# A change to a kernel

A Trainium2 kernel in raw Bass. Each change is traced through the code before it is run; then its result is given, and at the end why.

## The inputs

From the reference program:

~~~python
kernel_name = 'mk_lm_tower_d1_tok_ids512_r4_62af30'
~~~

The reference program's inputs, by name, type and shape:

~~~text
x: int32 [8, 512]
L0_tok_W: float32 [128, 50257]
L0_attn_P: float32 [8, 128, 128]
L0_attn_Q: float32 [8, 128, 128]
L0_attn_gamma: float32 [128]
L0_attn_beta: float32 [128]
L0_attn_W1: float32 [256, 128]
L0_attn_b1: float32 [256]
L0_attn_W2: float32 [128, 256]
L0_attn_b2: float32 [128]
L0_attn_Wp: float32 [128, 128]
L0_attn_bp: float32 [128]
L0_ffn_gate_w: float32 [64, 128]
L0_ffn_w1: float32 [64, 128, 64]
L0_ffn_w3: float32 [64, 128, 64]
L0_ffn_w2: float32 [64, 64, 128]
L0_ffn_sw1: float32 [128, 128]
L0_ffn_sw3: float32 [128, 128]
L0_ffn_sw2: float32 [128, 128]
~~~

## The kernel

This version passes the check below. Parts that the changes do not touch are left out, as marked.

~~~python
from contextlib import ExitStack
import concourse.bass as bass
from concourse import mybir
from concourse.alu_op_type import AluOpType as ALU
ACT = mybir.ActivationFunctionType
AXES = mybir.AxisListType
F32 = mybir.dt.float32
F32R = mybir.dt.float32r
BF16 = mybir.dt.bfloat16
I32 = mybir.dt.int32
U32 = mybir.dt.uint32
P = 128
TOP_K = 2
CAP = 256
ROUTE_SCALE = 2.5
LN_EPS = 1e-5
PADDING_IDX = 0
# ... lines 18 to 47 stand in the diff
    TILES = NB * C
    H = qT.shape[1]
    E = gateT.shape[1]
    EH = ew2.shape[1]
    PAIRS = E // 2
# ... lines 53 to 59 stand in the diff
    xbuf_v = xbuf.rearrange("(q e p r) d -> q p e (r d)", e=2, p=P, r=2)
    ybuf_v = ybuf.rearrange("(q e p r) d -> q p e (r d)", e=2, p=P, r=2)
    ZW = 1024
    PLACES = 4
    xbuf_z = xbuf.rearrange("(z p r) d -> z p (r d)", p=P, r=ZW // D)
    NZ = SLOTS * D // (P * ZW)
    ctx = ExitStack()
    with ctx:
        def sb(name, shape, dt=F32):
            return ctx.enter_context(nc.sbuf_tensor(name, shape, dt))
        def sem(name):
            return ctx.enter_context(nc.semaphore(name))
# ... lines 72 to 94 left out
        stats1, mv1 = sb("stats1", [P, C, 6]), sb("mv1", [P, C, 2])
        var1, rstd1, shift1 = sb("var1", [P, C]), sb("rstd1", [P, C]), sb("shift1", [P, C])
        xn = sb("xn", [P, C, D])
        x_hi, x_lo = sb("x_hi", [P, C, D], F32R), sb("x_lo", [P, C, D], F32R)
        xt_hi, xt_lo = sb("xt_hi", [P, S], F32R), sb("xt_lo", [P, S], F32R)
# ... lines 100 to 102 left out
        qz_hi, qz_lo = sb("qz_hi", [P, H, S], F32R), sb("qz_lo", [P, H, S], F32R)
# ... lines 104 to 108 left out
        z0 = sb("z0", [P, C, D])
        zt = sb("zt", [P, S])
        m1 = sb("m1", [P, 2, S])
# ... lines 112 to 118 stand in the diff
        index2 = sb("index2", [P, TOP_K, C])
        chosen = sb("chosen", [P, TOP_K, C, E])
        chosen_pos = sb("chosen_pos", [P, TOP_K, C, E])
        either = sb("either", [P, C, E], BF16)
        seen, seen_new = sb("seen", [P, E], BF16), sb("seen_new", [P, E])
# ... lines 124 to 128 left out
        slot_out = sb("slot_out", [P, TOP_K * C], I32)
# ... lines 130 to 141 left out
        banks = [ctx.enter_context(nc.psum_tensor(f"bank{k}", [P, S], F32)) for k in range(8)]
# ... lines 143 to 151 left out
        p_hi_made, p_lo_made = sem("p_hi_made"), sem("p_lo_made")
# ... lines 153 to 159 left out
        ln1_stats, ln1_mean, ln1_var = sem("ln1_stats"), sem("ln1_mean"), sem("ln1_var")
        ln1_rstd, ln1_shift, xn_ready = sem("ln1_rstd"), sem("ln1_shift"), sem("xn_ready")
        x_hi_ready, x_split = sem("x_hi_ready"), sem("x_split")
        xt_ready = sem("xt_ready")
        front_full, front_hi, front_free = sem("front_full"), sem("front_hi"), sem("front_free")
        state_step, state_hi, state_split = sem("state_step"), sem("state_hi"), sem("state_split")
        masked = sem("scores_masked")
        full = {n: sem(f"{n}_full") for n in BACK}
        free = {n: sem(f"{n}_free") for n in BACK}
# ... lines 169 to 171 left out
        ln3_rstd, ln3_shift, xf_ready = sem("ln3_rstd"), sem("ln3_shift"), sem("xf_ready")
        top_found, index_found, index_float = sem("top_found"), sem("index_found"), sem("index_float")
# ... lines 174 to 180 stand in the diff
        w13_landed = [sem(f"w13_landed{k}") for k in range(PLACES)]
        w2_landed = [sem(f"w2_landed{k}") for k in range(PLACES)]
# ... lines 183 to 192 left out
        def wait(eng, s, value):
            if not (isinstance(value, int) and value <= 0):
                eng.wait_ge(s, value)
        def carried(eng):
            eng.sem_inc(wait_carried, 1)
# ... lines 198 to 200 left out
        def _(sp):
# ... lines 202 to 240 left out
        def _(pool):
# ... lines 242 to 254 left out
            def gather(i, c):
                if c == 0:
                    wait(pool, emb_landed, i * (16 * C))
                    pool.tensor_copy(ids_now[:], ids_sb[:, tile_slice(i)]).then_inc(ids_copied, 1)
                    pool.wait_ge(ids_copied, i + 1)
                    wait(pool, emb_masked, i * C)
                    carried(pool)
                pool.indirect_dma_start(
                    out=gathered[:, c, :], out_offset=None, in_=embed,
                    in_offset=bass.IndirectOffsetOnAxis(ap=ids_now[:, c:c + 1], axis=0)).then_inc(emb_landed, 16)
            def inverse_deviation(out_ap, var, var_ready, ready, n):
                pool.wait_ge(var_ready, n)
                pool.tensor_tensor(out_ap[:], var[:], minus_half[:], ALU.pow).then_inc(ready, 1)
            def begin_stream(i):
                pool.wait_ge(emb_masked, i * C + C)
                pool.tensor_tensor(stream[:, tile_slice(i), :], emb[:],
                                   bp_sb[:].unsqueeze(1).broadcast_to([P, C, D]), ALU.add).then_inc(stream_begun, 1)
            def x_low(i):
                pool.wait_ge(x_hi_ready, i + 1)
                pool.tensor_tensor(x_lo[:], xn[:], x_hi[:].bitcast(F32), ALU.subtract).then_inc(x_split, 1)
            def state_low(i):
# ... lines 276 to 313 stand in the diff
            inverse_deviation(rstd1, var1, ln1_var, ln1_rstd, 1)
# ... lines 315 to 328 stand in the diff
                pool.wait_ge(slot_copied, i + 1)
                carried(pool)
                for m in range(TOP_K * C):
                    pool.indirect_dma_start(
                        out=y_got[k][:, m, :], out_offset=None, in_=ybuf,
                        in_offset=bass.IndirectOffsetOnAxis(ap=slot_now[k][:, m:m + 1], axis=0)).then_inc(y_landed[k], 16)
# ... lines 335 to 343 left out
        def _(act):
            act.preload_act_table(ACT.Sigmoid)
            def embed_in(i):
                act.wait_ge(emb_landed, i * (16 * C) + 16 * C)
                wait(act, xn_ready, i * C)
                wait(act, stream_begun, i)
                for c in range(C):
                    act.activation(emb[:, c, :], gathered[:, c, :], ACT.Copy,
                                   scale=not_pad[:, bass.ds(i * C + c, 1)]).then_inc(emb_masked, 1)
            def normalise(i):
                act.wait_ge(ln1_shift, i + 1)
                wait(act, x_split, i)
                for c in range(C):
# ... lines 357 to 368 stand in the diff
                wait(act, free["Y"], i)
                act.copy(xt[:], banks[front_bank("T1")][:]).then_inc(xt_ready, 1)
            def ln_mid_apply(n):
                act.wait_ge(ln2_shift, n)
                for c in range(C):
                    op = act.activation(z0[:, c, :], banks[back_bank("T2")][:, c * D:(c + 1) * D], ACT.Identity,
                                        scale=rstd2[:, c:c + 1], bias=shift2[:, c:c + 1])
                op.then_inc(free["T2"], 1)
            def gamma_beta(n):
                act.wait_ge(full["T3"], n)
                act.activation(zt[:], banks[back_bank("T3")][:], ACT.Identity, bias=beta_sb[:], scale=gamma_sb[:]).then_inc(free["T3"], 1)
            def relu(n, j):
                name = "W1a" if j == 0 else "W1b"
                act.wait_ge(full[name], n)
# ... lines 383 to 393 stand in the diff
            def gate_sigmoid(n):
                act.wait_ge(full["G"], n)
                act.activation(scores[:], banks[back_bank("G")][:, 0:C * E].rearrange("p (c e) -> p c e", e=E),
                               ACT.Sigmoid).then_inc(free["G"], 1)
            def shared_sigmoid(n):
# ... lines 399 to 415 stand in the diff
                            if behind:
                                gamma_beta(i)
# ... lines 418 to 444 stand in the diff
            batch(0, True, False)
            act.wait_ge(w_small, 16 * SMALL)
            with act.Fori(1, NB - 1) as i:
                batch(i, True, True)
            batch(NB - 1, False, True)
            ln_mid_apply(NB)
            gamma_beta(NB)
            relu(NB, 0)
            relu(NB, 1)
            ln_last_apply(NB, NB - 1)
# ... lines 455 to 460 stand in the diff
                act.activation(silu[k % 2][EH:P, :], banks[2 + k][0:EH, :], ACT.Silu).then_inc(silu_ready, 1)
            def y_out(q, k):
                act.wait_ge(y_full, q + 1)
                wait(act, y_stored[k], q * (16 // PLACES) - k * (16 // PLACES))
                act.activation(y_sb[k][:].rearrange("p e n -> p (e n)"), banks[6 + k % 2][:], ACT.Copy).then_inc(y_ready, 1)
            def y_store(q, k):
                act.wait_ge(y_ready, q + 1)
                act.dma_start(ybuf_v[bass.ds(q, 1)].rearrange("q p e n -> p (q e) n"), y_sb[k][:]).then_inc(y_stored[k], 16)
# ... lines 469 to 483 left out
            y_store(PAIRS - 1, PLACES - 1)
        @block.vector
# ... lines 486 to 494 stand in the diff
                for c in range(C):
                    dve.bn_stats(stats[:, c, :], source[:, c, :]).then_inc(s_stats, 1)
                dve.wait_ge(s_stats, n * C)
                carried(dve)
# ... lines 499 to 502 left out
            def shift(out_ap, mv, rstd, rstd_ready, ready, n):
                dve.wait_ge(rstd_ready, n)
                dve.scalar_tensor_tensor(out_ap[:], mv[:, :, 0], -1.0, rstd[:], ALU.mult, ALU.mult).then_inc(ready, 1)
            def ln_first(i):
                dve.wait_ge(emb_masked, i * C + C)
# ... lines 508 to 520 stand in the diff
                dve.tensor_tensor(state[:, 1, :], state[:, 0, :], b[:, D:2 * D], ALU.add).then_inc(state_step, 1)
                dve.wait_ge(state_step, i * 3 + 2)
                dve.tensor_tensor(state[:, 2, :], state[:, 1, :], b[:, 2 * D:3 * D], ALU.add).then_inc(state_step, 1)
                dve.wait_ge(state_step, i * 3 + 3)
                dve.sem_inc(front_free, 1)
            def residual(n):
                dve.wait_ge(full["Y"], n)
                dve.wait_ge(xt_ready, n)
                dve.tensor_tensor(vt[:], banks[back_bank("Y")][:], xt[:], ALU.add).then_inc(free["Y"], 1)
            def ln_mid(n):
                dve.wait_ge(full["T2"], n)
                v = banks[back_bank("T2")][:].rearrange("p (c d) -> p c d", d=D)
                mean_var(stats2, mv2, var2, v, ln2_stats, ln2_mean, ln2_var, n)
            def mlp_out(n):
                dve.wait_ge(full["W2"], n)
                dve.scalar_tensor_tensor(z2t[:], banks[back_bank("W2")][:], b2_sb[:], zt[:], ALU.add, ALU.add).then_inc(free["W2"], 1)
            def attn_out(n, i):
                dve.wait_ge(full["WP"], n)
                dve.wait_ge(stream_begun, n)
                h = stream[:, tile_slice(i), :]
                dve.tensor_tensor(h, banks[back_bank("WP")][:].rearrange("p (c d) -> p c d", d=D), h, ALU.add).then_inc(free["WP"], 1)
            def ln_last(n, i):
                dve.wait_ge(free["WP"], n)
                carried(dve)
                for c in range(C):
                    dve.bn_stats(stats3[:, c, :], stream[:, bass.ds(i * C + c, 1), :].rearrange("p a d -> p (a d)")).then_inc(ln3_stats, 1)
                dve.wait_ge(ln3_stats, n * C)
                carried(dve)
                for c in range(C):
                    dve.bn_aggr(mv3[:, c, :], stats3[:, c, :]).then_inc(ln3_mean, 1)
                dve.wait_ge(ln3_mean, n * C)
                dve.tensor_scalar(var3[:], mv3[:, :, 1], LN_EPS, None, ALU.add).then_inc(ln3_var, 1)
            def choose(n):
                dve.wait_ge(free["G"], n)
                carried(dve)
                for c in range(C):
                    dve.max(top8[:, c, :], scores[:, c, :]).then_inc(top_found, 1)
                dve.wait_ge(top_found, n * C)
                carried(dve)
                for c in range(C):
# ... lines 561 to 566 stand in the diff
                                  ALU.is_equal).then_inc(chosen_made, 1)
# ... lines 568 to 574 stand in the diff
                    op = dve.tensor_tensor(chosen_pos[:, k], before, chosen[:, k], ALU.mult)
                    op.then_inc(pos_made, 1)
                dve.sem_inc(free["C"], 1)
                dve.tensor_reduce(seen_new[:], either[:].rearrange("p c e -> p e c"), AXES.X, ALU.add).then_inc(seen_sum, 1)
                dve.wait_ge(pos_made, n * 3 - 1)
# ... lines 580 to 585 stand in the diff
                dve.wait_ge(kept_made, n * 2)
                dve.scalar_tensor_tensor(slot_f[:], index2[:], float(CAP), pos_in[:], ALU.mult, ALU.add).then_inc(slot_made, 1)
                dve.tensor_scalar(slot_drop[:], kept[:], -float(DROPPED), float(DROPPED), ALU.mult, ALU.add).then_inc(slot_made, 1)
                dve.wait_ge(slot_made, n * 2)
                dve.tensor_tensor(slot_out[:].rearrange("p (k c) -> p k c", c=C), slot_f[:], slot_drop[:], ALU.add).then_inc(slots_ready, 1)
                dve.tensor_copy(pair_slot[:, bass.ds(i, 1), :].rearrange("p b (k c) -> p (b k) c", c=C), slot_f[:])
                tops = top8[:, :, 0:TOP_K].rearrange("p c k -> p k c")
# ... lines 593 to 598 left out
                dve.tensor_tensor(weight[:], tops, top_inv[:].unsqueeze(1).broadcast_to([P, TOP_K, C]), ALU.mult).then_inc(weight_step, 1)
# ... lines 600 to 602 left out
            def shared_gate(n):
                dve.wait_ge(sig_ready, n)
                dve.tensor_tensor(gated[:], banks[back_bank("S1")][:], sig[:], ALU.mult).then_inc(free["S1"], 1)
                dve.wait_ge(free["S1"], n)
                dve.wait_ge(full["S3"], n)
                dve.tensor_tensor(hs[:], banks[back_bank("S3")][:], gated[:], ALU.mult).then_inc(free["S3"], 1)
            def shared_add(n, i):
# ... lines 610 to 675 stand in the diff
                wait(dve, gu_full, q - 1)
                dve.tensor_copy(rows_t[k % 2], banks[k % 2][:].rearrange("p (m s) -> p m s", s=P)).then_inc(rows_t_ready, 1)
            def hidden_of(q, k):
                dve.wait_ge(silu_ready, q + 1)
                wait(dve, y_full, q - 1)
                dve.tensor_tensor(hidden[k % 2][EH:P, :], banks[2 + k][EH:P, :], silu[k % 2][EH:P, :], ALU.mult).then_inc(hidden_ready, 1)
# ... lines 682 to 713 left out
        def _(pe):
            def product(out_ap, pairs, start=True, stop=True):
                last = None
                for n, (ah, al, bh, bl) in enumerate(pairs):
                    pe.matmul(out_ap, ah, bh, start=start and n == 0, stop=False)
                    pe.matmul(out_ap, ah, bl, start=False, stop=False)
# ... lines 720 to 731 stand in the diff
                    op = pe.transpose(dst[:, c * P:(c + 1) * P], src(c), identity[:])
                return op
            def t1(i):
                b = front_slot(i, "T1")
                pe.wait_ge(xn_ready, i * C + C)
                transposes(b, lambda c: xn[:, c, :]).then_inc(front_full, 1)
            def qz(i, h):
                b = front_slot(i, f"Q{h}")
                product(b[:], [(q_hi[:, h, :], q_lo[:, h, :], xt_hi[:], xt_lo[:])]).then_inc(front_full, 1)
            def outer(i):
# ... lines 742 to 745 left out
                op.then_inc(front_full, 1)
            def score(i, k):
                c, g = k // 2, k % 2
                b = front_slot(i, f"SC{k}")
                at = (slice(None), slice(HG * g, HG * g + HG), slice(c * P, (c + 1) * P))
                xs = slice(c * P, (c + 1) * P)
                product(b[:].rearrange("p (a b) -> p a b", b=P),
                        [(xt_hi[:, xs], xt_lo[:, xs], qz_hi[at], qz_lo[at])]).then_inc(front_full, 1)
            def weighted(i, k):
                c, g = k // 2, k % 2
                b = front_slot(i, f"U{k}")
                at = (slice(None), slice(HG * g, HG * g + HG), slice(c * P, (c + 1) * P))
                pe.wait_ge(masked, i * GROUPS + k + 1)
                pairs = [(x_hi[:, c, :], x_lo[:, c, :], sc_hi[:, k % 4], sc_lo[:, k % 4])]
                if c:
                    if k == 2:
                        pe.wait_ge(state_split, i + 1)
                    pairs.append((st_hi[:, c - 1, :], st_lo[:, c - 1, :], qz_hi[at], qz_lo[at]))
# ... lines 764 to 770 stand in the diff
                pe.wait_ge(free["Y"], n)
                transposes(b, lambda c: vt[:, c * P:(c + 1) * P]).then_inc(full["T2"], 1)
            def t3(n):
                b = back_slot(n, "T3")
                pe.wait_ge(free["T2"], n)
                transposes(b, lambda c: z0[:, c, :]).then_inc(full["T3"], 1)
            def mlp_in(n):
                pe.wait_ge(free["T3"], n)
# ... lines 779 to 781 left out
            def mlp_down(n):
                b = back_slot(n, "W2")
                pe.wait_ge(free["W1b"], n)
                pe.matmul(b[:], w2_sb[:, 0, :], m1[:, 0, :], start=True, stop=False)
                pe.matmul(b[:], w2_sb[:, 1, :], m1[:, 1, :], start=False, stop=True).then_inc(full["W2"], 1)
            def project(n):
# ... lines 788 to 791 left out
                op.then_inc(full["WP"], 1)
            def t4(n):
                b = back_slot(n, "T4")
                pe.wait_ge(xf_ready, n)
                transposes(b, lambda c: xf[:, c, :]).then_inc(full["T4"], 1)
            def gate(n):
                b = back_slot(n, "G")
                pe.wait_ge(free["T4"], n)
                for c in range(C):
                    op = pe.matmul(b[:, c * E:(c + 1) * E], xft[:, c * P:(c + 1) * P], gate_sb[:], start=True, stop=True)
                op.then_inc(full["G"], 1)
            def shared_in(n):
                for name, w in (("S1", sw1_sb), ("S3", sw3_sb)):
# ... lines 805 to 811 stand in the diff
                for c in range(C):
                    for before in range(c):
                        pe.matmul(b[:, c * E:(c + 1) * E], ones[:], either[:, before, :], start=False, stop=False)
                op = pe.matmul(b[:, 0:C * E], ones[:], seen[:].unsqueeze(1).broadcast_to([P, C, E]), start=False, stop=True)
# ... lines 816 to 843 stand in the diff
                for k in range(2, GROUPS):
                    score(i, k)
                    if behind:
                        if k == 2:
                            mlp_in(i)
                        if k == 3:
# ... lines 850 to 884 stand in the diff
                for m in range(4):
                    op = pe.transpose(banks[k % 2][:, m * P:(m + 1) * P],
                                      rows[k][:, m // 2, (m % 2) * D:(m % 2 + 1) * D], identity[:])
                op.then_inc(rows_t_full, 1)
            def gate_up(q, k):
                pe.wait_ge(rows_t_ready, q + 1)
                pe.wait_ge(w13_landed[k], q * (16 // PLACES) - k * (16 // PLACES) + 16)
                wait(pe, hidden_ready, q - (PLACES - 1))
# ... lines 893 to 896 left out
            def down(q, k):
                pe.wait_ge(hidden_ready, q + 1)
                pe.wait_ge(w2_landed[k], q * (16 // PLACES) - k * (16 // PLACES) + 16)
                wait(pe, y_ready, q - 1)
                for m in range(4):
                    op = pe.matmul(banks[6 + k % 2][:, m * D:(m + 1) * D], hidden[k % 2][EH:P, m * P:(m + 1) * P],
                                   w2e[k][EH:P, m // 2, :], start=True, stop=True)
                op.then_inc(y_full, 1)
            def expert_step(p, k):
                if not (isinstance(p, int) and p + 3 >= PAIRS):
                    rows_in(p + 3, (k + 3) % PLACES)
# ... lines 908 to 914 stand in the diff
            gate_up(1, 1)
            for p in range(PLACES):
                expert_step(p, p)
            with pe.Fori(1, PAIRS // PLACES - 1) as g:
# ... lines 919 to 922 left out
def kernel(**inputs):
# ... lines 924 to 929 left out
    e, _, eh = a["L0_ffn_w1"].shape
# ... lines 931 to 962 left out
~~~

## The check

Each version is built for the chip and then run in the instruction-level simulator with its race detector on. The run must end, and the outputs must be finite and agree with the reference within bounds. A version can fail by a data race, a semaphore race, a deadlock, NaN or inf, wrong values, a read of memory that it has not written, or a refusal by the build. The simulator fills memory that was never written with NaN and refuses most reads of bytes that still belong to an earlier tile.

## Change 1, to the kernel above

~~~diff
--- before.py
+++ after.py
@@ -18,30 +18,34 @@
 DROPPED = 1 << 20
 HEADS = 8
 GROUPS = 8
-FRONT = ["T1"] + [f"Q{_h}" for _h in range(HEADS)] + ["SC0", "X", "SC1"]
+FRONT = [f"Q{_h}" for _h in range(HEADS)] + ["SC0", "X", "SC1"]
 for _k in range(GROUPS - 2):
     FRONT += [f"SC{_k + 2}", f"U{_k}"]
-FRONT += ["U6", "U7"]
-BACK = ["Y", "T2", "T3", "W1a", "W1b", "W2", "WP", "T4", "G", "S1", "S3", "C", "SW2"]
+FRONT += ["U6", "T1", "U7"]
 NF = len(FRONT)
 FRONT_BANKS = 5
-BACK_BANKS = 3
 def front_bank(name):
     return FRONT.index(name) % FRONT_BANKS
-def front_before(name):
+def front_count(i, name):
+    if name == "T1":
+        return 1 if isinstance(i, int) and i == 0 else (i - 1) * NF + (FRONT.index("T1") + 2)
+    return i * NF + (FRONT.index(name) + 2 - (name == "U7" and isinstance(i, int) and i == LAST_BATCH))
+def front_before(i, name):
+    if name == "T1":
+        i = i - 1
     at = FRONT.index(name)
     if at >= FRONT_BANKS:
-        return at - FRONT_BANKS + 1
+        return i * NF + (at - FRONT_BANKS + 2)
     last = max(k for k in range(NF) if k % FRONT_BANKS == at)
-    return last + 1 - NF
+    return i * NF + (last + 2 - NF)
+LAST_BATCH = 7
+BACK = {
+    "Y": (0, "G", -1), "W1b": (0, "Y", 0), "WP": (0, "W1b", 0), "G": (0, "WP", 0),
+    "SW2": (1, "S3", 0), "T3": (1, "SW2", -1), "C": (1, "T3", 1), "T4": (1, "C", -1), "S3": (1, "T4", 0),
+    "T2": (2, "S1", -1), "W1a": (2, "T2", 0), "W2": (2, "W1a", 0), "S1": (2, "W2", 0),
+}
 def back_bank(name):
-    return FRONT_BANKS + BACK.index(name) % BACK_BANKS
-def back_before(name):
-    at = BACK.index(name)
-    if at >= BACK_BANKS:
-        return BACK[at - BACK_BANKS], False
-    last = max(k for k in range(len(BACK)) if k % BACK_BANKS == at)
-    return BACK[last], True
+    return FRONT_BANKS + BACK[name][0]
 def tower(nc, ids, embed, pT, qT, gamma, beta, w1T, b1, w2T, b2, wpT, bp, gateT, ew13, ew2, sw1, sw3, sw2, out):
     NB, S, D = out.shape
     C = S // P
@@ -53,7 +57,7 @@
     SLOTS = E * CAP
     HG = H // 2
     SCORE_SCALE = 1.0 / (H * float(D) ** 0.5)
-    assert D == P and C == 4 and H == HEADS and H * C // HG == GROUPS and CAP == 2 * P and EH == P // 2
+    assert NB == LAST_BATCH + 1 and D == P and C == 4 and H == HEADS and H * C // HG == GROUPS and CAP == 2 * P and EH == P // 2
     out_v = out.rearrange("b (c p) d -> b p c d", p=P)
     xbuf = nc.dram_tensor("expert_rows_in", (SLOTS, D), F32, kind="Internal").ap()
     ybuf = nc.dram_tensor("expert_rows_out", (SLOTS, D), F32, kind="Internal").ap()
@@ -112,7 +116,7 @@
         z2t = sb("z2t", [P, S])
         stats3, mv3 = sb("stats3", [P, C, 6]), sb("mv3", [P, C, 2])
         var3, rstd3, shift3 = sb("var3", [P, C]), sb("rstd3", [P, C]), sb("shift3", [P, C])
-        xf = sb("xf", [P, C, D])
+        xf, xf_send = sb("xf", [P, C, D]), sb("xf_send", [P, C, D])
         xft = sb("xft", [P, S])
         scores = sb("scores", [P, C, E])
         top8, index8 = sb("top8", [P, C, 8]), sb("index8", [P, C, 8], U32)
@@ -174,7 +178,7 @@
         chosen_made, either_made = sem("chosen_made"), sem("either_made")
         seen_sum, seen_made = sem("seen_sum"), sem("seen_made")
         pos_made, kept_made, slot_made = sem("pos_made"), sem("kept_made"), sem("slot_made")
-        slots_ready, rows_sent = sem("slots_ready"), sem("rows_sent")
+        slots_ready, send_ready, rows_sent = sem("slots_ready"), sem("send_ready"), sem("rows_sent")
         weight_step, weight_ready = sem("weight_step"), sem("weight_ready")
         sig_ready, gated_ready = sem("sig_ready"), sem("gated_ready")
         rows_landed = [sem(f"rows_landed{k}") for k in range(PLACES)]
@@ -276,38 +280,43 @@
                 pool.wait_ge(state_hi, i + 1)
                 pool.tensor_tensor(st_lo[:], state[:], st_hi[:].bitcast(F32), ALU.subtract).then_inc(state_split, 1)
             def mask(i, k):
-                pool.wait_ge(front_free, i * NF + FRONT.index(f"SC{k}") + 1)
+                pool.wait_ge(front_free, front_count(i, f"SC{k}"))
                 carried(pool)
                 pool.affine_select(out=sc_hi[:, k % 4], in_=sc_hi[:, k % 4].bitcast(F32), compare_op=ALU.is_ge,
                                    fill=0.0, base=0, pattern=[[0, HG], [1, P]], channel_multiplier=-1)
                 pool.affine_select(out=sc_lo[:, k % 4], in_=sc_lo[:, k % 4].bitcast(F32), compare_op=ALU.is_ge,
                                    fill=0.0, base=0, pattern=[[0, HG], [1, P]], channel_multiplier=-1).then_inc(masked, 1)
-            def dispatch(n):
-                pool.wait_ge(slots_ready, n)
-                carried(pool)
-                for m in range(TOP_K * C):
-                    pool.indirect_dma_start(
-                        out=xbuf, out_offset=bass.IndirectOffsetOnAxis(ap=slot_out[:, m:m + 1], axis=0),
-                        in_=xf[:, m % C, :], in_offset=None,
-                        bounds_check=SLOTS - 1, oob_is_err=False).then_inc(rows_sent, 16)
-            def batch(i, more, behind):
+            def dispatch(n, m):
+                if m == 0:
+                    pool.wait_ge(send_ready, n)
+                    pool.wait_ge(slots_ready, n)
+                    carried(pool)
+                pool.indirect_dma_start(
+                    out=xbuf, out_offset=bass.IndirectOffsetOnAxis(ap=slot_out[:, m:m + 1], axis=0),
+                    in_=xf_send[:, m % C, :], in_offset=None,
+                    bounds_check=SLOTS - 1, oob_is_err=False).then_inc(rows_sent, 16)
+            def batch(i, more, behind, routed):
+                if more:
+                    for c in range(C):
+                        gather(i + 1, c)
                 if behind:
                     inverse_deviation(rstd2, var2, ln2_var, ln2_rstd, i)
                 for k in range(GROUPS):
                     mask(i, k)
                     if k == 1:
                         state_low(i)
-                    if k < C and more:
-                        gather(i + 1, k)
+                    if k == 3 and more:
+                        inverse_deviation(rstd1, var1, ln1_var, ln1_rstd, i + 2)
                     if k == 4 and behind:
                         inverse_deviation(rstd3, var3, ln3_var, ln3_rstd, i)
-                    if k == 6 and more:
-                        inverse_deviation(rstd1, var1, ln1_var, ln1_rstd, i + 2)
+                    if k >= 3 and routed:
+                        dispatch(i - 1, k - 3)
                 if more:
                     begin_stream(i + 1)
                     x_low(i + 1)
-                if behind:
-                    dispatch(i)
+                if routed:
+                    for m in range(5, TOP_K * C):
+                        dispatch(i - 1, m)
             pool.wait_ge(w_ids, 16)
             for c in range(C):
                 gather(0, c)
@@ -315,14 +324,18 @@
             pool.wait_ge(w_bp, 16)
             begin_stream(0)
             x_low(0)
-            batch(0, True, False)
+            batch(0, True, False, False)
+            batch(1, True, True, False)
             pool.wait_ge(zero_filled, 16 * NZ)
-            with pool.Fori(1, NB - 1) as i:
-                batch(i, True, True)
-            batch(NB - 1, False, True)
+            with pool.Fori(2, NB - 1) as i:
+                batch(i, True, True, True)
+            batch(NB - 1, False, True, True)
             inverse_deviation(rstd2, var2, ln2_var, ln2_rstd, NB)
+            for m in range(TOP_K * C):
+                dispatch(NB - 1, m)
             inverse_deviation(rstd3, var3, ln3_var, ln3_rstd, NB)
-            dispatch(NB)
+            for m in range(TOP_K * C):
+                dispatch(NB, m)
             def fetch(i, k):
                 wait(pool, tiles_done, i - 1)
                 pool.tensor_copy(slot_now[k][:], pair_slot[:, bass.ds(i, 1), :].rearrange("p b m -> p (b m)")).then_inc(slot_copied, 1)
@@ -357,12 +370,13 @@
                     act.activation(xn[:, c, :], emb[:, c, :], ACT.Identity, scale=rstd1[:, c:c + 1],
                                    bias=shift1[:, c:c + 1]).then_inc(xn_ready, 1)
             def x_high(i):
-                wait(act, front_full, i * NF)
+                if not isinstance(i, int) or i > 0:
+                    act.wait_ge(front_full, front_count(i - 1, "U7"))
                 act.wait_ge(xn_ready, i * C + C)
                 act.copy(x_hi[:], xn[:]).then_inc(x_hi_ready, 1)
             def leading(i, name, dst, scale=1.0):
                 b = banks[front_bank(name)]
-                act.wait_ge(front_full, i * NF + FRONT.index(name) + 1)
+                act.wait_ge(front_full, front_count(i, name))
                 src = b[:] if len(dst.shape) == 2 else b[:].rearrange("p (a b) -> p a b", b=P)
                 act.activation(dst, src, ACT.Copy, scale=scale).then_inc(front_hi, 1)
             def keep_xt(i):
@@ -383,11 +397,15 @@
                 act.activation(m1[:, j, :], banks[back_bank(name)][:], ACT.Relu, bias=b1_sb[:, j:j + 1]).then_inc(free[name], 1)
             def ln_last_apply(n, i):
                 act.wait_ge(ln3_shift, n)
-                wait(act, rows_sent, (n - 1) * (16 * TOP_K * C))
+                wait(act, send_ready, n - 1)
                 for c in range(C):
                     op = act.activation(xf[:, c, :], stream[:, bass.ds(i * C + c, 1), :].rearrange("p a d -> p (a d)"),
                                         ACT.Identity, scale=rstd3[:, c:c + 1], bias=shift3[:, c:c + 1])
                 op.then_inc(xf_ready, 1)
+            def send_copy(n):
+                act.wait_ge(xf_ready, n)
+                wait(act, rows_sent, (n - 1) * (16 * TOP_K * C))
+                act.copy(xf_send[:], xf[:]).then_inc(send_ready, 1)
             def copy_xft(n):
                 act.wait_ge(full["T4"], n)
                 act.activation(xft[:], banks[back_bank("T4")][:], ACT.Copy).then_inc(free["T4"], 1)
@@ -399,17 +417,19 @@
                 act.wait_ge(full["S1"], n)
                 act.activation(sig[:], banks[back_bank("S1")][:], ACT.Sigmoid).then_inc(sig_ready, 1)
             def batch(i, more, behind):
-                leading(i, "T1", xt_hi[:])
-                leading(i, "Q0", qz_hi[:, 0, :], SCORE_SCALE)
-                keep_xt(i)
-                for name in FRONT[FRONT.index("Q1"):]:
+                for name in FRONT:
                     k = int(name[-1]) if name != "X" else 0
-                    if name.startswith("Q"):
+                    if name == "T1":
+                        if more:
+                            leading(i + 1, "T1", xt_hi[:])
+                    elif name.startswith("Q"):
                         leading(i, name, qz_hi[:, k, :], SCORE_SCALE)
-                        if name == "Q5" and behind:
-                            ln_mid_apply(i)
+                        if name == "Q0":
+                            keep_xt(i)
                     elif name.startswith("SC"):
                         leading(i, name, sc_hi[:, k % 4])
+                        if name == "SC0" and behind:
+                            ln_mid_apply(i)
                         if name == "SC1":
                             act.wait_ge(state_step, i * 3 + 3)
                             act.copy(st_hi[:], state[:]).then_inc(state_hi, 1)
@@ -418,27 +438,30 @@
                         if name == "SC2" and behind:
                             relu(i, 0)
                             relu(i, 1)
-                        if name == "SC5" and more:
+                        if name == "SC3" and more:
                             embed_in(i + 1)
                         if name == "SC6" and behind:
                             ln_last_apply(i, i - 1)
-                        if name == "SC7" and behind:
-                            copy_xft(i)
                     elif name.startswith("U"):
                         c, g = k // 2, k % 2
                         leading(i, name, ut_hi[:, HG * g:HG * g + HG, c * P:(c + 1) * P])
+                        if name == "U4" and more:
+                            normalise(i + 1)
                         if name == "U5" and behind:
+                            copy_xft(i)
+                        if name == "U7" and behind:
                             gate_sigmoid(i)
                             shared_sigmoid(i)
-                        if name == "U6" and more:
-                            normalise(i + 1)
                 if more:
                     x_high(i + 1)
+                if behind:
+                    send_copy(i)
             act.wait_ge(pad_made, 1)
             embed_in(0)
             act.wait_ge(w_q, 16)
             act.copy(q_hi[:], raw_q[:]).then_inc(q_hi_made, 1)
             normalise(0)
+            leading(0, "T1", xt_hi[:])
             x_high(0)
             act.wait_ge(w_p, 16)
             act.copy(p_hi[:], raw_p[:]).then_inc(p_hi_made, 1)
@@ -455,6 +478,7 @@
             copy_xft(NB)
             gate_sigmoid(NB)
             shared_sigmoid(NB)
+            send_copy(NB)
             def silu_of(q, k):
                 act.wait_ge(gu_full, q + 1)
                 wait(act, hidden_ready, q - 1)
@@ -486,9 +510,6 @@
         def _(dve):
             dve.wait_ge(w_ids, 16)
             dve.tensor_scalar(not_pad[:], ids_sb[:], float(PADDING_IDX), None, ALU.not_equal).then_inc(pad_made, 1)
-            for name in BACK:
-                if name in [back_before(x)[0] for x in BACK if back_before(x)[1]]:
-                    dve.sem_inc(free[name], 1)
             dve.sem_inc(seen_made, 1)
             def mean_var(stats, mv, var, source, s_stats, s_mean, s_var, n):
                 carried(dve)
@@ -508,13 +529,18 @@
                 mean_var(stats1, mv1, var1, emb, ln1_stats, ln1_mean, ln1_var, i + 1)
             def rest(i, name, hi, lo, scale=1.0):
                 b = banks[front_bank(name)]
-                at = FRONT.index(name)
-                dve.wait_ge(front_hi, i * (NF - 1) + (at + 1 if at < FRONT.index("X") else at))
+                count = front_count(i, name)
+                after_x = FRONT.index(name) > FRONT.index("X")
+                if name == "T1":
+                    count = count - i if isinstance(i, int) else (i - 1) * (NF - 1) + (FRONT.index("T1") + 1)
+                else:
+                    count = i * (NF - 1) + (count - i * NF if isinstance(i, int) else FRONT.index(name) + 2) - after_x
+                dve.wait_ge(front_hi, count)
                 src = b[:] if len(hi.shape) == 2 else b[:].rearrange("p (a b) -> p a b", b=P)
                 dve.scalar_tensor_tensor(lo, src, scale, hi.bitcast(F32), ALU.mult, ALU.subtract).then_inc(front_free, 1)
             def states(i):
                 b = banks[front_bank("X")]
-                dve.wait_ge(front_full, i * NF + FRONT.index("X") + 1)
+                dve.wait_ge(front_full, front_count(i, "X"))
                 wait(dve, state_split, i)
                 dve.tensor_copy(state[:, 0, :], b[:, 0:D]).then_inc(state_step, 1)
                 dve.wait_ge(state_step, i * 3 + 1)
@@ -561,6 +587,7 @@
                     dve.max_index(index8[:, c, :], top8[:, c, :], scores[:, c, :]).then_inc(index_found, 1)
                 dve.wait_ge(index_found, n * C)
                 dve.tensor_copy(index2[:], index8[:, :, 0:TOP_K].rearrange("p c k -> p k c")).then_inc(index_float, 1)
+            def choose_either(n):
                 dve.wait_ge(index_float, n)
                 dve.tensor_tensor(chosen[:], index2[:].unsqueeze(3).broadcast_to([P, TOP_K, C, E]),
                                   expert_iota[:].unsqueeze(1).unsqueeze(1).broadcast_to([P, TOP_K, C, E]),
@@ -568,7 +595,7 @@
                 dve.wait_ge(chosen_made, n)
                 dve.tensor_tensor(either[:], chosen[:, 0], chosen[:, 1], ALU.add).then_inc(either_made, 1)
                 dve.wait_ge(either_made, n)
-            def route(n, i):
+            def route(n):
                 dve.wait_ge(full["C"], n)
                 before = banks[back_bank("C")][:, 0:C * E].rearrange("p (c e) -> p c e", e=E)
                 for k in range(TOP_K):
@@ -580,6 +607,7 @@
                 dve.tensor_reduce(pos[:], chosen_pos[:], AXES.X, ALU.add).then_inc(pos_made, 1)
                 dve.wait_ge(seen_sum, n)
                 dve.tensor_tensor(seen[:], seen[:], seen_new[:], ALU.add).then_inc(seen_made, 1)
+            def slots(n, i):
                 dve.wait_ge(pos_made, n * 3)
                 dve.tensor_scalar(kept[:], pos[:], float(CAP), None, ALU.is_lt).then_inc(kept_made, 1)
                 dve.tensor_scalar(pos_in[:], pos[:], float(CAP - 1), None, ALU.min).then_inc(kept_made, 1)
@@ -610,66 +638,81 @@
                 dve.wait_ge(full["SW2"], n)
                 h = stream[:, tile_slice(i), :]
                 dve.tensor_tensor(h, banks[back_bank("SW2")][:].rearrange("p (c d) -> p c d", d=D), h, ALU.add).then_inc(free["SW2"], 1)
-            def batch(i, more, behind):
-                rest(i, "T1", xt_hi[:], xt_lo[:])
-                if behind:
-                    residual(i)
-                for name in FRONT[FRONT.index("Q0"):]:
+            def batch(i, more, behind, routed):
+                for name in FRONT:
                     k = int(name[-1]) if name != "X" else 0
-                    if name.startswith("Q"):
+                    if name == "T1":
+                        if more:
+                            rest(i + 1, "T1", xt_hi[:], xt_lo[:])
+                    elif name.startswith("Q"):
                         rest(i, name, qz_hi[:, k, :], qz_lo[:, k, :], SCORE_SCALE)
+                        if name == "Q1" and routed:
+                            shared_add(i - 1, i - 2)
                         if name == "Q2" and behind:
                             ln_mid(i)
-                        if name == "Q5" and behind:
+                        if name == "Q7" and behind:
                             shift(shift2, mv2, rstd2, ln2_rstd, ln2_shift, i)
                     elif name == "X":
                         states(i)
+                        if routed:
+                            choose_either(i - 1)
                     elif name.startswith("SC"):
                         rest(i, name, sc_hi[:, k % 4], sc_lo[:, k % 4])
-                        if name == "SC3" and behind:
-                            mlp_out(i)
-                        if name == "SC4" and behind:
-                            attn_out(i, i - 1)
-                            ln_last(i, i - 1)
-                        if name == "SC6" and behind:
-                            shift(shift3, mv3, rstd3, ln3_rstd, ln3_shift, i)
+                        if name == "SC3":
+                            if behind:
+                                mlp_out(i)
+                            if routed:
+                                route(i - 1)
+                        if name == "SC4":
+                            if behind:
+                                attn_out(i, i - 1)
+                                ln_last(i, i - 1)
+                            if more:
+                                ln_first(i + 1)
+                        if name == "SC5" and routed:
+                            slots(i - 1, i - 2)
+                        if name == "SC6":
+                            if behind:
+                                shift(shift3, mv3, rstd3, ln3_rstd, ln3_shift, i)
+                            if more:
+                                shift(shift1, mv1, rstd1, ln1_rstd, ln1_shift, i + 2)
                     else:
                         c, g = k // 2, k % 2
                         at = (slice(None), slice(HG * g, HG * g + HG), slice(c * P, (c + 1) * P))
                         rest(i, name, ut_hi[at], ut_lo[at])
-                        if name == "U4" and more:
-                            ln_first(i + 1)
-                        if name == "U5":
-                            if more:
-                                shift(shift1, mv1, rstd1, ln1_rstd, ln1_shift, i + 2)
-                            if behind:
-                                choose(i)
-                                shared_gate(i)
                 if behind:
-                    route(i, i - 1)
-                    shared_add(i, i - 1)
+                    shared_gate(i)
+                    choose(i)
+                residual(i + 1)
             ln_first(0)
             shift(shift1, mv1, rstd1, ln1_rstd, ln1_shift, 1)
             dve.wait_ge(q_hi_made, 1)
             dve.tensor_tensor(q_lo[:], raw_q[:], q_hi[:].bitcast(F32), ALU.subtract).then_inc(q_lo_made, 1)
+            rest(0, "T1", xt_hi[:], xt_lo[:])
             dve.wait_ge(p_hi_made, 1)
             dve.tensor_tensor(p_lo[:], raw_p[:], p_hi[:].bitcast(F32), ALU.subtract).then_inc(p_lo_made, 1)
-            batch(0, True, False)
+            batch(0, True, False, False)
             dve.wait_ge(w_small, 16 * SMALL)
             dve.wait_ge(const_made, 6)
-            with dve.Fori(1, NB - 1) as i:
-                batch(i, True, True)
-            batch(NB - 1, False, True)
-            residual(NB)
+            batch(1, True, True, False)
+            with dve.Fori(2, NB - 1) as i:
+                batch(i, True, True, True)
+            batch(NB - 1, False, True, True)
             ln_mid(NB)
+            shared_add(NB - 1, NB - 2)
             shift(shift2, mv2, rstd2, ln2_rstd, ln2_shift, NB)
+            choose_either(NB - 1)
+            route(NB - 1)
+            slots(NB - 1, NB - 2)
             mlp_out(NB)
             attn_out(NB, NB - 1)
             ln_last(NB, NB - 1)
             shift(shift3, mv3, rstd3, ln3_rstd, ln3_shift, NB)
             choose(NB)
+            choose_either(NB)
+            route(NB)
+            slots(NB, NB - 1)
             shared_gate(NB)
-            route(NB, NB - 1)
             shared_add(NB, NB - 1)
             def rows_out(q, k):
                 dve.wait_ge(rows_t_full, q + 1)
@@ -720,12 +763,11 @@
                     last = pe.matmul(out_ap, al, bh, start=False, stop=stop and n == len(pairs) - 1)
                 return last
             def front_slot(i, name):
-                value = i * NF + front_before(name)
-                wait(pe, front_free, value)
+                wait(pe, front_free, front_before(i, name))
                 return banks[front_bank(name)]
             def back_slot(n, name):
-                before, _ = back_before(name)
-                pe.wait_ge(free[before], n)
+                _, before, further = BACK[name]
+                wait(pe, free[before], n + further)
                 return banks[back_bank(name)]
             def transposes(dst, src):
                 for c in range(C):
@@ -764,7 +806,7 @@
                 product(b[:].rearrange("p (a b) -> p a b", b=P), pairs).then_inc(front_full, 1)
             def y_product(n):
                 b = back_slot(n, "Y")
-                pe.wait_ge(front_free, n * NF)
+                pe.wait_ge(front_free, front_count(n - 1, "U7"))
                 product(b[:], [(p_hi[:, h, :], p_lo[:, h, :], ut_hi[:, h, :], ut_lo[:, h, :]) for h in range(H)]).then_inc(full["Y"], 1)
             def t2(n):
                 b = back_slot(n, "T2")
@@ -805,7 +847,11 @@
                     b = back_slot(n, name)
                     pe.matmul(b[:], w[:], xft[:], start=True, stop=True).then_inc(full[name], 1)
             def counts(n):
-                b = back_slot(n, "C")
+                if n is NB:
+                    pe.wait_ge(free["SW2"], NB)
+                    b = banks[back_bank("C")]
+                else:
+                    b = back_slot(n, "C")
                 pe.wait_ge(either_made, n)
                 pe.wait_ge(seen_made, n)
                 pe.matmul(b[:, 0:C * E], upper[:], either[:], start=True, stop=False)
@@ -816,28 +862,24 @@
                 op.then_inc(full["C"], 1)
             def shared_out(n):
                 b = back_slot(n, "SW2")
-                pe.wait_ge(free["S3"], n + 1)
+                pe.wait_ge(free["S3"], n)
                 for c in range(C):
                     op = pe.matmul(b[:, c * D:(c + 1) * D], hs[:, c * P:(c + 1) * P], sw2_sb[:], start=True, stop=True)
                 op.then_inc(full["SW2"], 1)
-            def batch(i, behind):
-                t1(i)
-                if behind:
-                    y_product(i)
-                pe.wait_ge(front_free, i * NF + 1)
+            def batch(i, more, behind, routed):
+                pe.wait_ge(front_free, front_count(i, "T1"))
                 for h in range(H):
-                    if h == 3:
-                        if FRONT_BANKS != 5:
-                            raise ValueError("the bank of T1 is that of Q4")
-                        if behind:
-                            t2(i)
-                    if h == 4:
+                    if h == 2 and routed:
+                        shared_out(i - 1)
+                    if h == 3 and behind:
+                        t2(i)
+                    if front_bank(f"Q{h}") == front_bank("T1"):
                         pe.wait_ge(xt_ready, i + 1)
                     qz(i, h)
-                pe.wait_ge(front_free, i * NF + FRONT.index("Q3") + 1)
+                pe.wait_ge(front_free, front_count(i, f"Q{HG - 1}"))
                 score(i, 0)
                 outer(i)
-                pe.wait_ge(front_free, i * NF + FRONT.index("Q7") + 1)
+                pe.wait_ge(front_free, front_count(i, f"Q{H - 1}"))
                 score(i, 1)
                 if behind:
                     t3(i)
@@ -850,35 +892,41 @@
                             mlp_down(i)
                         if k == 4:
                             project(i)
-                        if k == 7:
-                            t4(i)
                     weighted(i, k - 2)
+                    if k == 2 and routed:
+                        counts(i - 1)
+                if behind:
+                    t4(i)
+                weighted(i, GROUPS - 2)
+                if more:
+                    t1(i + 1)
                 if behind:
                     gate(i)
                     shared_in(i)
-                weighted(i, GROUPS - 2)
                 weighted(i, GROUPS - 1)
-                if behind:
-                    counts(i)
-                    shared_out(i)
+                y_product(i + 1)
             pe.wait_ge(const_made, 6)
+            t1(0)
             pe.wait_ge(q_lo_made, 1)
-            batch(0, False)
+            pe.wait_ge(p_lo_made, 1)
+            batch(0, True, False, False)
             pe.wait_ge(w_small, 16 * SMALL)
-            pe.wait_ge(p_lo_made, 1)
-            with pe.Fori(1, NB) as i:
-                batch(i, True)
-            y_product(NB)
+            batch(1, True, True, False)
+            with pe.Fori(2, NB - 1) as i:
+                batch(i, True, True, True)
+            batch(NB - 1, False, True, True)
+            shared_out(NB - 1)
             t2(NB)
             t3(NB)
             mlp_in(NB)
+            counts(NB - 1)
             mlp_down(NB)
             project(NB)
             t4(NB)
             gate(NB)
             shared_in(NB)
+            shared_out(NB)
             counts(NB)
-            shared_out(NB)
             def rows_in(q, k):
                 pe.wait_ge(rows_landed[k], q * (16 // PLACES) - k * (16 // PLACES) + 16)
                 wait(pe, rows_t_ready, q - 1)
@@ -908,7 +956,8 @@
                 if not (isinstance(p, int) and p + 2 >= PAIRS):
                     gate_up(p + 2, (k + 2) % PLACES)
                 down(p, k)
-            pe.wait_ge(free["SW2"], NB + 1)
+            pe.wait_ge(free["SW2"], NB)
+            pe.wait_ge(free["C"], NB)
             for q in range(3):
                 rows_in(q, q)
             gate_up(0, 0)
~~~

### Trace

1. Hunks in order.
   - FRONT moves T1 between U6 and U7. `front_count` is new and `front_before` is rewritten. BACK becomes a table on PSUM banks 5, 6 and 7.
   - `xf_send` and `send_ready` are new.
   - Pool: `mask` counts, gathers at the top of a batch, and dispatch split per column and run one batch late.
   - ACT: `x_high` and `leading` counts, `send_copy`, a new order in `batch`, and a tail with `send_copy(NB)`.
   - DVE: the initial increments of `free[...]` are removed, `rest` counts change, `choose` and `route` are split into `choose_either`, `route` and `slots`, and batch and tail are reordered.
   - PE: back slots from the table, a special case in `counts`, `shared_out` waiting `n`, a new batch order, a new tail, and final waits on SW2 and C.

2. Front counts. FRONT is Q0..Q7 (0-7), SC0 8, X 9, SC1 10, SC2 11, U0 12, up to SC6 19, U4 20, SC7 21, U5 22, U6 23, T1 24, U7 25, so NF=26. T1(0) is issued first.
   - Q0(0) has count 2. T1(1) has 26. U7(0) has 27, and Q0(1) has 28.
   - In batch 7 T1 is absent, and `name == "U7" and ... i == LAST_BATCH` gives 7*26+26=208, the true total.
   - The register form for T1(i+1) is i*26+26, equal to the integer form. These agree.

3. Front banks. T1 is on bank 4, after SC6 (index 19).
   - T1(i+1) waits i*26+21, which is SC6's count.
   - Q0(i) waits i*26+1, which is U7(i-1).
   - Q4(0) has value 0 and so no wait of its own, but `pe.wait_ge(front_free, front_count(i, "T1"))` at the batch's start covers it. Q4 is also held by `xt_ready, i + 1`, because `front_bank("Q4")` equals T1's bank.
   - Could ACT's `keep_xt` read bank 4 together with DVE's `rest` of T1? ACT has first waited for Q0, which PE issued only after T1's `front_free`. Closed.

4. `front_hi` in `rest`. X contributes nothing, so a batch adds 25. T1(0) gives 1. T1(1) gives 26-1=25. Q0(1) gives 25+2=27, against T1(0) plus 25 from batch 0 and then one more, which is 27. U7(7) gives 175+26-1=200, and the total of ACT increments is 8*25=200. The counts match.

5. Operand lifetimes in the front. Is `xt_hi` overwritten by T1(i+1) while PE still reads it? Its printed readers, `qz` and `score`, precede `t1(i+1)` on PE. The Trainium skill's TensorE page says matmuls complete in program order, so `front_full` of T1 covers them. `outer`'s body is left out, but it is issued earlier too. `x_hi` is held until U7 by `front_count(i - 1, "U7")`. `xn` is held by `x_split` and by ACT's own earlier wait for T1.

6. Back banks in a middle batch, i=3.
   - Bank 5 runs Y(3), W1b(3), WP(3), G(3), Y(4). The waits are Y at 3, W1b at 3, WP at 3, G at 3.
   - Bank 6 runs SW2(2), T3(3), C(2), T4(3), S3(3). The waits are S3 at 2, SW2 at 2, T3 at 3, C at 2, T4 at 3.
   - Bank 7 runs T2, W1a, W2, S1, with T2 waiting S1 at 2.
   - In batch 1 the waits on SW2, C and S1 are 0 and fall away, which makes up for the removed initial increments.

7. `dve.sem_inc(free["C"], 1)` follows two tensor ops without a wait. Could T4(i) overwrite bank 6 early? `t4` also waits `xf_ready`, which follows ACT's `ln3_shift`. DVE issues that after `dve.wait_ge(pos_made, n * 3 - 1)`, so both reads of C are complete.

8. Pool in the loop. At k=3 `dispatch(i - 1, 0)` waits `slots_ready`, made at DVE's SC5. Does SC5 need anything later on Pool? Before SC5 comes U2, which needs mask 2, already issued. `rstd1`'s inverse at k=3 precedes the dispatch, while `rstd3`'s at k=4 is needed only at SC6. No cycle.

9. End of a loop batch. DVE `shared_gate(i)` needs S3(i) and `sig_ready`. ACT gives the latter after U7, and PE issues `shared_in(i)` before `weighted(i, 7)`. `residual(i+1)` needs Y(i+1), which needs `front_free` of U7 and G(i), both reachable. `shared_out(i)` runs only in the next batch, after `shared_gate(i)`. The steady state advances.

10. Tail, first part. PE issues `shared_out(7)`, `t2(8)`, `t3(8)`, `mlp_in(8)`, `counts(7)`, `mlp_down(8)`, `project(8)`, `t4(8)`, `gate(8)`, `shared_in(8)`. DVE issues `ln_mid(8)`, `shared_add(7)`, `shift2`, `choose_either(7)`, `route(7)`, `slots(7)`, `mlp_out`, `attn_out`, `ln_last`, `shift3`, `choose(8)`. C(7) waits T3 at 8, given by ACT's `gamma_beta(8)`. Pool's `dispatch(7)` waits for `slots(7)` and then makes `rstd3`. All of that is satisfiable.

11. Tail, last part. PE goes on with `shared_out(NB)` and then `counts(NB)`. DVE goes on with `choose_either(NB)`, `route(NB)`, `slots(NB, NB - 1)`, `shared_gate(NB)`, `shared_add(NB, NB - 1)`. Do the two orders fit?
   - `shared_out(8)` begins with `back_slot`, which waits `free["S3"]` at 8, and then waits the same again by `pe.wait_ge(free["S3"], n)`.
   - The printed increment of `free["S3"]` is in `shared_gate`, on the `hs` product. By then `shared_gate(1..7)` have run, so the value is 7. The removed initial loop adds nothing.
   - `shared_gate(8)` lies behind `route(8)` on DVE. `route(8)` opens with `dve.wait_ge(full["C"], n)`, with n=8.
   - `full["C"]` is incremented in `counts`. `counts(1..7)` give 7, and the eighth is `counts(8)`, which PE issues after `shared_out(8)`. It also waits `free["SW2"]` at 8, itself given by `shared_add(8)`, last on DVE.
   - Thus PE waits for DVE's `shared_gate(8)`, while DVE waits for PE's `counts(8)`. Each engine's stream is sequential and nothing else feeds either semaphore, so the cycle holds on every schedule.

12. Other tail places. `slots(8)` would rewrite `slot_out` while `dispatch(7)`'s DMAs may still read it, since `rows_sent` is awaited only in ACT's `send_copy(8)`. No printed DVE wait covers that, and lines 580 to 585 are only partly visible. It lies behind `route(8)` and is never reached. `xf_send` is written by `send_copy` before `send_ready`, and read after it, so it is initialised. Its growth is 2 KiB per partition.

13. Weighing. Loop batches check out in counts, banks and buffers. The one certain fault is the crossed order of the final `shared_out(NB)`/`counts(NB)` against `route(NB)`/`shared_gate(NB)`. The possible race on `slot_out` stands behind it. The forecast is that the run stops with PE waiting for `free["S3"]` to reach 8 and DVE for `full["C"]` to reach 8.

Verdict before the run: it deadlocks (chance of passing: 3 in 100).

### Result

The version deadlocked.

~~~text
DeadlockException: Deadlock detected!
simulate(): machine quiescent with 9 timeline(s) still parked — deadlock:
  Core 0: DVE waits for PE, PE waits for DVE.
  The program has branches, so an instruction said to be still to come may never run.
  Core 0: DVE is stuck at I-2130 (TensorTensor, kernel.py:602): C_full (Sem141) is 7 and must be >= 8. PE I-3461 (Matmult, kernel.py:861) would add 1, but comes 13 instructions after I-3446, where PE is stuck.
  Core 0: PE is stuck at I-3446 (EventSemaphore, just before kernel.py:867): S3_free (Sem156) is 7 and must be >= 8. DVE I-2160 (TensorTensor, kernel.py:636) would add 1, but comes 19 instructions after I-2130, where DVE is stuck.
  Core 0: SP is stuck at I-89 (DMACopy, kernel.py:219): rows_sent (Sem184) is 896 and must be >= 1024. PL I-602 (DMACopy, kernel.py:294) would add 16, but comes 2 instructions after I-599, where PL is stuck; 7 more instructions would add to it.
  Core 0: ACT is stuck at I-1192 (Activation, kernel.py:485): gu_full (Sem203) is 0 and must be >= 1. PE I-3483 (Matmult, kernel.py:942) would add 1, but comes 30 instructions after I-3446, where PE is stuck; 11 more instructions would add to it.
  Core 0: PL is stuck at I-599 (EventSemaphore, just before kernel.py:294): slots_ready (Sem182) is 7 and must be >= 8. DVE I-2145 (TensorTensor, kernel.py:618) would add 1, but co
~~~

## Trying a fix

Step 11: DVE lacks `C_full` 8 because PE is short of `S3_free` 8, behind `route(NB)`. `shared_gate(NB)` and `shared_add(NB, NB - 1)` must precede it, since `counts(NB)` also awaits SW2. Step 12's unguarded `slot_out` needs DVE to await `send_ready`, after `rows_sent` 896.

~~~diff
--- before.py
+++ after.py
@@ -616,4 +616,5 @@
                 dve.tensor_scalar(slot_drop[:], kept[:], -float(DROPPED), float(DROPPED), ALU.mult, ALU.add).then_inc(slot_made, 1)
                 dve.wait_ge(slot_made, n * 2)
+                dve.wait_ge(send_ready, n)
                 dve.tensor_tensor(slot_out[:].rearrange("p (k c) -> p k c", c=C), slot_f[:], slot_drop[:], ALU.add).then_inc(slots_ready, 1)
                 dve.tensor_copy(pair_slot[:, bass.ds(i, 1), :].rearrange("p b (k c) -> p (b k) c", c=C), slot_f[:])
@@ -710,9 +711,9 @@
             shift(shift3, mv3, rstd3, ln3_rstd, ln3_shift, NB)
             choose(NB)
+            shared_gate(NB)
+            shared_add(NB, NB - 1)
             choose_either(NB)
             route(NB)
             slots(NB, NB - 1)
-            shared_gate(NB)
-            shared_add(NB, NB - 1)
             def rows_out(q, k):
                 dve.wait_ge(rows_t_full, q + 1)
~~~

S3, SW2 and C now follow one another on bank 6 in the same order on PE and DVE. `send_copy(8)` needs only the DMAs of `dispatch(7)`, whose slots already exist, so the added wait closes no cycle; in the loop ACT has passed that copy already. The remaining risk is an ordering in the expert stage, much of it left out, which the deadlock kept from running. Chance of passing: 82 in 100.

The patched version passed the check.

The run confirms both edits together, though not on a chip. The new DVE order cures the deadlock. Neither hunk was run alone, so the `slot_out` wait is argued from the code, not proven. It orders slightly more than the hazard needs: `slots(8)` also waits for the last `xf_send` copy. That copy needs more than the DMAs of `dispatch(7)`: it waits `xf_ready` at 8 and follows `gate_sigmoid(NB)` and `shared_sigmoid(NB)` on ACT. None of these needs `slots(8)`, so the added wait still closes no cycle. DVE's `choose_either(NB)` can no longer overlap the shared expert's last products. The delayed dispatch and the change's loop order stay. The printed lines show no further place to mend.

## Why change 1 failed

The deciding rule comes from the code: each engine's stream runs in order, so two engines stop for good when each wait lies before the increment that the other needs. Before the change DVE's batch ran `shared_gate` before `route`, and PE ran `counts` before `shared_out`, so the orders fitted.

`SW2` held a second cycle behind the first. `counts(NB)` waits `free["SW2"]` at `NB`, which `shared_add(NB, NB - 1)` gives, and that stood after `route(NB)` on DVE. Moving `shared_gate(NB)` alone would have left it.

For `slot_out` the rule is that a rewrite must come after the DMAs that read it. `ln_last_apply` used to wait on `rows_sent` before writing `xf`, which came ahead of `choose` and the slots. The change moved that wait to `send_copy`, which the loop's `slots` still follow but the last one did not.

A chip would hang on the crossed waits too; the Trainium skill's page "Debugging Trainium Hangs" lists unsatisfiable semaphore waits as a cause.

The trace in hindsight. The forecast was right, and step 11 decided it.

False in step 11: `shared_add(8)` is "last on DVE"; it ends the tower's tail, and expert work such as `rows_out` is defined to follow.

False in step 12: "lines 580 to 585 are only partly visible"; the diff prints all six, with no wait on `rows_sent`. Also false is "awaited only in ACT's `send_copy(8)`": `send_copy` waits on it for earlier batches as well, and the message shows SP waiting for 1024.

The `slot_out` race that step 12 suspects follows from the printed lines for `slots(8)`, but no run showed it. The patched version lacks it: `slots` there waits `send_ready` at n, and `send_copy(8)` gives that only after `rows_sent` has reached 896.

Step 11's claim that nothing else feeds either semaphore rested partly on left-out lines. The message bears it out: for each of the two it names one instruction still to come and mentions no other.

To carry over. When a pipelined kernel's work is delayed by a batch and its drain is written out by hand, lay the engines' tail sequences side by side. Follow each wait to its increment, and from there to any wait ahead of that increment on its engine. No such chain, over two engines or more, may come back to an increment that lies behind the wait it started from.
